# A change to a kernel

A Trainium2 kernel in Tile. Each change is traced through the code before it is run; then its result is given, and at the end why.

## The inputs

The reference program's inputs, by name, type and shape:

~~~text
x: float32 [4, 128, 64, 64]
L0_conv_Wq: float32 [128, 128]
L0_conv_bq: float32 [128]
L0_conv_Wk: float32 [128, 128]
L0_conv_bk: float32 [128]
L0_conv_Wv: float32 [128, 128]
L0_conv_bv: float32 [128]
L1_conv_weightsxx: float32 [64, 64, 5]
L1_conv_weightsidentity: float32 [64, 64, 6]
L1_conv_XhatXhat: float32 [128, 128, 5, 5]
L1_conv_identity: float32 [128, 128, 1, 1]
L1_conv_indsxx: int32 [5, 5]
L1_conv_indsidentity: int32 [5, 5]
L2_conv_Wx: float32 [128, 128]
L2_conv_bx: float32 [128]
L2_conv_Wp: float32 [128, 128]
L2_conv_bp: float32 [128]
L2_conv_f_conv_w: float32 [64, 4]
L2_conv_f_conv_b: float32 [64]
L2_conv_f_Wd: float32 [64, 64]
L2_conv_f_bd: float32 [64]
L2_conv_f_WB: float32 [64, 64]
L2_conv_f_WC: float32 [64, 64]
L2_conv_f_Alog: float32 [64, 64]
L2_conv_f_D: float32 [64]
L2_conv_r_conv_w: float32 [64, 4]
L2_conv_r_conv_b: float32 [64]
L2_conv_r_Wd: float32 [64, 64]
L2_conv_r_bd: float32 [64]
L2_conv_r_WB: float32 [64, 64]
L2_conv_r_WC: float32 [64, 64]
L2_conv_r_Alog: float32 [64, 64]
L2_conv_r_D: float32 [64]
L3_conv_offset_w1: float32 [128, 128, 3, 3]
L3_conv_offset_b1: float32 [128]
L3_conv_offset_w2: float32 [18, 128, 1, 1]
L3_conv_offset_b2: float32 [18]
L3_conv_main_w: float32 [128, 128, 3, 3]
L3_conv_main_b: float32 [128]
~~~

## The kernel

This version passes the check below. Parts that the changes do not touch are left out, as marked.

~~~python
from contextlib import ExitStack
from itertools import chain
import concourse.bass as bass
import concourse.tile as tile
from concourse import mybir
from concourse._compat import with_exitstack
from concourse.masks import make_identity
F32 = mybir.dt.float32
I32 = mybir.dt.int32
AF = mybir.ActivationFunctionType
ALU = mybir.AluOpType
AX = mybir.AxisListType
PSUM = bass.MemoryType.PSUM
DRAM = bass.MemoryType.DRAM
P = 128
GROUPS = 32
GN_EPS = 1e-5
CH = 1024
MM = 512
HALF = P // 2
PAD = 2
Z_LOW, Z_HIGH = 1e-25, 1e25
PRODUCT, HOP, SLOT, PACE, ENDPACE, AHEAD = 0.86, 1.7, 0.7, 2.8, 1.5, 4
BQ, BK, BX, BP, CONVB, BD, DSKIP, MAINB, CONVW, ALOG = 0, 1, 2, 3, 4, 5, 6, 7, 8, 12
# ... lines 25 to 41 left out
):
    nc = tc.nc
    B, C, H, W = x.shape
    L = H * W
    NCH = L // CH
    NST = vecs.shape[1] - ALOG
    KC = 4
    SG, NI = 32, P // 32
    NTAP = xhat.shape[1]
    HP, WP = H + 2 * PAD, W + 2 * PAD
    NJT = L // P
    NM = L // MM
    TPM = MM // P
    RPM = MM // W
    scale = float(C) ** -0.5
    xf = x.rearrange("b c h w -> b c (h w)")
    of = out.rearrange("b c h w -> b c (h w)")
    const = ctx.enter_context(tc.tile_pool(name="const", bufs=1))
    small = ctx.enter_context(tc.tile_pool(name="small", bufs=2))
    dram = ctx.enter_context(tc.tile_pool(name="dram", bufs=2, space=DRAM))
    ps = ctx.enter_context(tc.tile_pool(name="ps", bufs=1, space=PSUM))
    pools, ready = {}, set()
    more = None
    def bank(tag, name):
        return pools.get(tag, ps).tile([P, MM], F32, tag=tag, name=name)
    vec = const.tile([P, ALOG + NST], F32, name="vec")
    nc.scalar.dma_start(vec, vecs)
    wv = const.tile([P, C], F32, name="wv")
    nc.scalar.dma_start(wv, mats[:, 2, :])
    lower = ExitStack()
    pools["big"] = lower.enter_context(tc.tile_pool(name="big", bufs=1))
    pools["bg"] = lower.enter_context(tc.tile_pool(name="bg", bufs=2))
    setup = ExitStack()
    early = setup.enter_context(tc.tile_pool(name="early", bufs=1))
    wm = early.tile([P, 4, C], F32, name="wm")
    nc.scalar.dma_start(wm, mats[:, :4, :])
    wback = const.tile([P, 2, C], F32, name="wback")
# ... lines 79 to 81 left out
    ident = const.tile([P, P], F32, name="ident")
    make_identity(nc, ident)
    ones = const.tile([P, P], F32, name="ones")
    nc.gpsimd.memset(ones, 1.0)
    mhalf = const.tile([P, 1], F32, name="mhalf")
    nc.gpsimd.memset(mhalf, -0.5)
    gcols = const.tile([P, 2, 32], F32, name="gcols")
    nc.gpsimd.memset(gcols, 0.0)
    gsz = C // GROUPS
    def col(i):
        return vec[:, i : i + 1]
    ssm_sb = early.tile([P, 3, HALF], F32, name="ssm_sb")
    nc.scalar.dma_start(ssm_sb, ssm)
    bdiag = const.tile([P, 3, C], F32, name="bdiag")
# ... lines 96 to 99 left out
    NK, NQ = P // SG, NST // NI
    a_neg = const.tile([P, NK * NQ], F32, name="a_neg")
    every = early.tile([P, NK, NQ, NI], F32, name="every")
# ... lines 103 to 108 left out
    sel = const.tile([P, SG], F32, name="sel")
    skip = const.tile([P, P], F32, name="skip")
    wqk = const.tile([P, C], F32, name="wqk")
    bqk = const.tile([P, 1], F32, name="bqk")
    bv_c = const.tile([P, 1], F32, name="bv_c")
    nc.scalar.dma_start(bv_c, bv.rearrange("o c -> c o"))
    with tc.tile_pool(name="qk", bufs=1) as tmp:
        wt = tmp.tile([P, 2, C], F32, name="wt")
# ... lines 117 to 126 left out
    zall = const.tile([P, B * NJT], F32, name="zall")
    zsel = const.tile([P, 1], F32, name="zsel")
    nc.vector.tensor_reduce(zsel, ident[:, 0:P:32], AX.X, ALU.add)
    wtap = const.tile([P, KC, C], F32, name="wtap")
    edge = const.tile([P, KC - 1], F32, name="edge")
    cbias = small.tile([P, 1], F32, tag="cbias", bufs=1, name="cbias")
    hbias = const.tile([P, 1], F32, name="hbias")
    def scan_constants():
# ... lines 135 to 150 left out
        mine = early.tile([P, NI], F32, name="mine")
# ... lines 152 to 167 left out
    SUM12, SUM34, HSUM, HDIF = 5, 6, 7, 8
    LSUM, LDIF = 9, 12
    cs = const.tile([P, 15, C], F32, name="cs")
    m3 = cs[:, : main_w.shape[1], :]
    kept = dram.tile([P, NTAP, C], F32, tag="kept", bufs=1, name="kept")
    kept_sums = dram.tile([P, 10, C], F32, tag="kept_s", bufs=1, name="kept_sums")
    def build_conv_weights(tmp, cw):
        taps5 = cw
        xx_sb = tmp.tile([P, NTAP, C], F32, name="xx_sb")
        nc.sync.dma_start(xx_sb, xhat)
        id_sb = tmp.tile([P, C], F32, name="id_sb")
        nc.sync.dma_start(id_sb, identity)
        picked = tmp.tile([P, 2, NTAP, C // 2], F32, name="picked")
        for n, (which, table, inds) in enumerate((("xx", wxx, indsxx), ("id", wid, indsid))):
# ... lines 182 to 185 left out
            tab = tmp.tile([P, nr, oc], F32, name=f"tab{which}")
            nc.sync.dma_start(tab, table)
            ii = tmp.tile([P, NTAP], I32, name=f"ii{which}")
            nc.sync.dma_start(ii, inds.to_broadcast([P, NTAP]))
            fi = tmp.tile([P, NTAP], F32, name=f"fi{which}")
            nc.vector.tensor_copy(fi, ii)
            ng = tmp.tile([P, NTAP], F32, name=f"ng{which}")
# ... lines 193 to 195 left out
            for r in range(nr):
                hit = tmp.tile([P, NTAP], F32, name=f"hit{which}{r}")
# ... lines 198 to 207 left out
            def every(ap):
                return ap.rearrange("p k (o t) -> p k o t", t=2)[:, :NTAP, :, t]
# ... lines 210 to 222 left out
    ASIZE, VSIZE = HP * (W + PAD) + PAD, (H + 2) * (W + 2) + PAD
    def large(n, name):
        return pools["big"].tile([P, ASIZE], F32, tag=f"A{n % 2}", name=name)
    shared = {}
    def exchange(b):
        if b not in shared:
            shared[b] = shared.get(b - 1)
            if shared[b] is None:
                shared[b] = pools["big"].tile([P, L], F32, tag="xt", name="exchange")
        return shared[b]
    NRING = 8
    gn_work = const.tile([P, 2, 2 * 32], F32, name="gn_work")
    gn_sums = const.tile([P, 2, 32 // gsz], F32, name="gn_sums")
    def stats_tile(name):
        return small.tile([P, NM, 6], F32, tag=f"gn_st{name[0]}", name=f"st_{name}")
    class Sums:
        def __init__(self, name):
            self.sums = small.tile([P, 2, NM], F32, tag=f"gn_su{name[0]}", name=f"su_{name}")
            self.away = small.tile([P, 1], F32, tag=f"gn_aw{name[0]}", name=f"aw_{name}")
            self.begun = False
        def sum(self, i):
            return self.sums[:, 0, i : i + 1]
        def squares(self, i, x, pixel):
            if not self.begun:
                nc.scalar.activation(self.away, pixel, AF.Identity, scale=-1.0)
                self.begun = True
            out = junk if len(x.shape) == 2 else junk.rearrange("p (h w) -> p h w", w=W)
            nc.scalar.activation(
                out, x, AF.Square, bias=self.away, accum_out=self.sums[:, 1, i : i + 1]
            )
        def aggregate(self):
            total = gn_sums[:, 0, 0:2]
            nc.vector.tensor_reduce(total, self.sums, AX.X, ALU.add)
            nc.vector.tensor_scalar(gcols[:, :, 0], total, 1.0 / L, None, ALU.mult)
            nc.vector.tensor_tensor(self.away, gcols[:, 0, 0:1], self.away, ALU.add)
            nc.vector.scalar_tensor_tensor(
                gcols[:, 1, 0:1], self.away, self.away, gcols[:, 1, 0:1], ALU.mult, ALU.subtract
            )
    junk = const.tile([P, MM], mybir.dt.bfloat16, name="junk")
    def group_norm(st, name):
        def tile(tag, *shape):
            return small.tile([P, *shape], F32, tag=f"gn_{tag}", name=f"{tag}_{name}")
# ... lines 265 to 269 left out
        turned, after = gn_work[:, 0], gn_work[:, 1]
# ... lines 271 to 277 left out
        total = gn_sums[:, 0]
        nc.vector.tensor_reduce(total, means, AX.X, ALU.add)
        wide = total.unsqueeze(2).to_broadcast([P, 32 // gsz, gsz])
# ... lines 281 to 284 left out
        total = gn_sums[:, 1]
        nc.vector.tensor_reduce(total, means, AX.X, ALU.add)
        wide = total.unsqueeze(2).to_broadcast([P, 32 // gsz, gsz])
# ... lines 288 to 295 left out
    def normalise(dst, src, gn):
        nc.scalar.activation(dst, src, AF.Identity, scale=gn[0], bias=gn[1])
    def attention_start(b, xn):
# ... lines 299 to 305 left out
        v = pools["big"].tile([P, VSIZE], F32, tag="V", name=f"v_{b}")
        v = v[:, : NJT * C].rearrange("p (j c) -> p j c", c=C)
        pvs = {}
        def piece(i):
            cut = bass.ts(i, L // 4)
            normalise(xn[:, cut], xn[:, cut], gn)
        def keys(i):
            tag = "saz"[i % 3] if b == 0 else "s" if i < 3 else ("s", "s2")[i % 2]
            pvs[i] = bank(tag, f"pv_{b}_{i}").rearrange("p (t c) -> p t c", c=C)
            for t in range(TPM):
                nc.tensor.matmul(
                    pvs[i][:, t, :], xn[:, bass.ts(i * TPM + t, P)], wv, start=True, stop=True
                )
        def take(i):
            nc.scalar.copy(v[:, i * TPM : (i + 1) * TPM, :], pvs.pop(i))
# ... lines 321 to 335 left out
    def attention(b, xs, xn, v, st, safe, loads):
        ring = exchange(b).rearrange("p (r m) -> p r m", m=MM)
        later = {}
        rq, acc, zp, mb = {}, {}, {}, {}
        N = NM * NJT
        def after(u, n, f, *args):
            later.setdefault(u + n, []).append((f, args))
        def queries(blk):
            pr = bank("s", f"pr_{b}_{blk}")
            nc.tensor.matmul(pr, wqk, xn[:, bass.ts(blk, MM)], start=True, stop=True)
            rq[blk] = pools["bg"].tile([P, MM], F32, tag="r", name=f"r_{b}_{blk}")
            nc.scalar.activation(rq[blk], pr, AF.Identity, bias=bqk)
        def row_max(blk):
            part = small.tile([P, TPM, NM], F32, tag="part", name=f"part_{b}_{blk}")
# ... lines 350 to 357 left out
            m = small.tile([P, TPM], F32, tag="rmax", name=f"rmax_{b}_{blk}")
# ... lines 359 to 361 left out
            mb[blk] = pools["bg"].tile([P, MM], F32, tag="w", bufs=4, name=f"mb_{b}_{blk}")
            nc.scalar.copy(mb[blk], pb)
        def spread(dst, cols):
            for t in range(TPM):
                nc.tensor.matmul(
                    dst[:, bass.ts(t, P)], cols[:, t : t + 1].to_broadcast([P, P]), ident,
                    start=True, stop=True,
                )
        def scores(u):
            blk, j = divmod(u, NJT)
            sc = bank(("s", "s2")[u % 2], f"sc_{b}_{u}")
            nc.tensor.matmul(sc, xn[:, bass.ts(j, P)], rq[blk], start=True, stop=True)
            pt = ring[:, u % NRING, :]
            if safe:
                nc.vector.tensor_tensor(pt, sc, mb[blk], ALU.subtract)
                nc.scalar.activation(pt, pt, AF.Exp)
            else:
                nc.scalar.activation(pt, sc, AF.Exp)
        def values(u):
            blk, j = divmod(u, NJT)
            if j == 0:
                acc[blk] = bank("a", f"acc_{b}_{blk}")
            nc.tensor.matmul(
                acc[blk], v[:, j, :], ring[:, u % NRING, :], start=j == 0, stop=j == NJT - 1
            )
        due = []
        def sums_due(u):
            beside = "collected" in ready
            ready.discard("collected")
            if due and due[0][1] <= u and (beside or u >= due[0][2]):
                sums(due.pop(0)[0])
                return PRODUCT
            return 0.0
        def sums(u):
            blk, j = divmod(u, NJT)
            if j == 3:
                zp[blk] = bank("z", f"zp_{b}_{blk}")
            for g in range(4):
                nc.tensor.matmul(
                    zp[blk][g * 32 : (g + 1) * 32, :], ones[:, :32],
                    ring[:, (u - 3 + g) % NRING, :], start=j == 3, stop=j == NJT - 1,
                    tile_position=(0, g * 32), skip_group_check=True,
                )
# ... lines 405 to 407 left out
        def side_sums(u):
            blk, j = divmod(u, NJT)
            eng, e = (nc.vector, nc.gpsimd)[j % 2], "dp"[j % 2]
            if j < 2:
                sides[blk, e] = fill.tile([P, MM], F32, tag=f"side{e}", name=f"side{e}_{blk}")
                eng.tensor_copy(sides[blk, e], ring[:, u % NRING, :])
            else:
                s = sides[blk, e]
                eng.tensor_tensor(s, s, ring[:, u % NRING, :], ALU.add)
        def evict_sums(blk):
            zs = None
            if not fill:
                zs = pools["bg"].tile([P, MM], F32, tag="zs", bufs=1, name=f"zs_{b}_{blk}")
                nc.scalar.copy(zs, zp.pop(blk))
            state[blk] = None, zs
        def evict(blk):
            raw = pools["bg"].tile([P, MM], F32, tag="raw", bufs=1, name=f"raw_{b}_{blk}")
            nc.scalar.copy(raw, acc.pop(blk))
            state[blk] = raw, state[blk][1]
# ... lines 427 to 439 left out
        def invert(blk):
            raw, pz = state[blk]
            z = zall[:, b * NJT + blk * TPM : b * NJT + (blk + 1) * TPM]
            nc.vector.tensor_copy(z, pz[:, :TPM])
            zr = small.tile([P, TPM], F32, tag="zr", name=f"zr_{b}_{blk}")
            nc.vector.reciprocal(zr, z)
            state[blk] = raw, zr
        def widen_out(blk):
            raw, zr = state[blk]
            pb = bank("z", f"pzb_{b}_{blk}")
            spread(pb, zr)
            state[blk] = raw, pb
        def settle(blk):
            raw, pb = state.pop(blk)
            cut = bass.ts(blk, MM)
            nc.vector.tensor_tensor(pb, raw, pb, ALU.mult)
            nc.vector.scalar_tensor_tensor(
                xs[:, cut], pb, bv_c, xs[:, cut], ALU.add, ALU.add, accum_out=st.sum(blk)
            )
            st.squares(blk, xs[:, cut], xs[:, 0:1])
# ... lines 460 to 462 left out
        HELD = 4
# ... lines 464 to 499 left out
        def taps_to(n):
            k = MM // C
            to = ring[:, n, :].rearrange("p (k c) -> p k c", c=C)
            part = kept[:, n * k : min((n + 1) * k, NTAP), :]
            if not fill and part.shape[1]:
                nc.sync.dma_start(to[:, : part.shape[1], :], part)
        values(N - 4)
        yield PRODUCT
        while due:
            sums(due.pop(0)[0])
            yield PRODUCT
        for n in range(NRING - 4):
            taps_to(n)
        if not fill:
            sums(N - 1)
            yield PRODUCT
        taps_to(NRING - 4)
        evict_sums(blk)
        values(N - 3)
        taps_to(NRING - 3)
        yield PRODUCT
        turn(blk)
        values(N - 2)
        taps_to(NRING - 2)
        yield PRODUCT
        invert(blk)
        values(N - 1)
        widen_out(blk)
        evict(blk)
        yield PRODUCT
        settle(blk)
        ready.add((b, "attended"))
        if b > 0:
            ready.add("convolving")
    def conv(b, xs, tag, st, weights, k, finish, name, residual=False):
# ... lines 535 to 537 left out
        xp = pools["big"].tile([P, size], F32, tag=tag, name=f"xp{name}_{b}")
# ... lines 539 to 542 left out
        nc.gpsimd.memset(xp[:, pad : hp - pad, wp - pad :], 0.0)
        gn = yield from group_norm(st, f"{name}{b}")
        xh = xs.rearrange("p (h w) -> p h w", w=W)
        def piece(i):
            h0, h1 = i * H // 4, (i + 1) * H // 4
            normalise(xp[:, pad + h0 : pad + h1, pad : pad + W], xh[:, h0:h1, :], gn)
        piece(0)
        yield HOP / 2
        piece(1)
        done = None
        for i in range(NM):
            if i < 2:
                piece(2 + i)
            acc = bank("saz"[i % 3], f"pc{name}_{b}_{i}")
            for t in range(k * k):
                dy, dx = divmod(t, k)
                y = i * RPM + dy
                nc.tensor.matmul(
                    acc.rearrange("p (r w) -> p r w", w=W), weights[:, t, :],
                    xp[:, y : y + RPM, dx : dx + W],
                    start=t == 0, stop=t == k * k - 1 and not residual,
                )
                if t == 2 and done is not None:
                    finish(*done)
                if t % 3 == 2:
                    yield 3 * PRODUCT
            if residual:
                nc.tensor.matmul(acc, ident, xs[:, bass.ts(i, MM)], start=False, stop=True)
            yield PRODUCT
            done = i, acc
        yield HOP
        finish(*done)
    def last_weights():
        half, above = cs[:, LSUM : LSUM + 3, :], cs[:, LDIF : LDIF + 3, :]
        nc.vector.tensor_tensor(half, m3[:, 0:3, :], m3[:, 6:9, :], ALU.add)
        nc.vector.tensor_scalar(half, half, 0.5, None, ALU.mult)
        nc.vector.scalar_tensor_tensor(above, m3[:, 3:6, :], -0.5, half, ALU.mult, ALU.add)
        nc.vector.scalar_tensor_tensor(half, m3[:, 3:6, :], 0.5, half, ALU.mult, ALU.add)
    def conv_last(b, xs, st, finish):
        CK = CH // W // 2
        xp = pools["big"].tile([P, VSIZE], F32, tag="V", name=f"xpl_{b}")
        rows = xp[:, : (H + 2) * W].rearrange("p (h w) -> p h w", w=W)
        nc.gpsimd.memset(rows[:, 0, :], 0.0)
        nc.gpsimd.memset(rows[:, H + 1, :], 0.0)
        gn = yield from group_norm(st, f"m{b}")
        xh = xs.rearrange("p (h w) -> p h w", w=W)
        def flat(t):
            return t.rearrange("p (h w) -> p h w", w=W)
        def piece(c):
            h0, h1 = 2 * CK * c + (c > 0), min(2 * CK * (c + 1) + 1, H)
            normalise(rows[:, 1 + h0 : 1 + h1, :], xh[:, h0:h1, :], gn)
        combined = {}
        def combine(c):
            d = [rows[:, 2 * CK * c + k : 2 * CK * (c + 1) + k - 1 : 2, :] for k in range(4)]
            made = []
            for eng, pairs in (
                (nc.gpsimd, ((2, 1, ALU.subtract), (3, 1, ALU.subtract))),
                (nc.vector, ((1, 2, ALU.add), (0, 2, ALU.subtract))),
            ):
                two = pools["hc"].tile([P, CH], F32, tag="hc", name=f"cb_{b}_{c}_{len(made)}")
                for n, (i, j, op) in enumerate(pairs):
                    made.append(flat(two[:, bass.ts(n, MM)]))
                    eng.tensor_tensor(made[-1], d[i], d[j], op)
            combined[c] = made
        def banks_of(c):
            if c % 2:
                return [bank(tag, f"pl{tag}_{b}_{c}") for tag in "sazy"]
            two = [
                pools["wide"].tile([P, CH], F32, tag="da", bufs=2, name=f"pl{n}_{b}_{c}")
                for n in range(2)
            ]
            return [t[:, bass.ts(h, MM)] for t in two for h in range(2)]
        def products(acc, view, w):
            for n, dx in enumerate((1, 0, 2)):
                to = slice(max(1 - dx, 0), W - max(dx - 1, 0))
                of_ = slice(max(dx - 1, 0), W - max(1 - dx, 0))
                nc.tensor.matmul(
                    flat(acc)[:, :, to], cs[:, w + dx, :], view[:, :, of_],
                    start=n == 0, stop=n == 2, skip_group_check=True,
                )
        def part(c, y):
            return xs[:, bass.ts(c, CH)].rearrange("p (h t w) -> p h t w", t=2, w=W)[:, :, y, :]
        piece(0)
# ... lines 626 to 628 left out
        for c in range(NCH):
            t_, o_, s_, e_ = banks_of(c)
            diff, odd, total, even = combined.pop(c)
            products(t_, diff, LDIF)
            products(s_, total, LSUM)
            products(e_, even, 0)
            products(o_, odd, 6)
# ... lines 636 to 638 left out
            ts_ = pools["bg"].tile([P, MM], F32, tag="w", bufs=4, name=f"t_{b}_{c}")
            nc.scalar.copy(ts_, t_)
            nc.gpsimd.tensor_tensor(part(c, 0), part(c, 0), flat(ts_), ALU.add)
            nc.gpsimd.tensor_tensor(part(c, 1), part(c, 1), flat(ts_), ALU.subtract)
            for y, own in enumerate((e_, o_)):
                nc.vector.scalar_tensor_tensor(
                    part(c, y), flat(s_), col(MAINB), part(c, y), ALU.add, ALU.add
                )
            for y, own in enumerate((e_, o_)):
                nc.vector.tensor_tensor(part(c, y), flat(own), part(c, y), ALU.add)
            finish(c)
            yield HOP
    def more_weights(cw, to):
        w = [cw[:, n * 5 : (n + 1) * 5, :] for n in range(3)]
        half, dif = to[:, 0], to[:, 1]
        nc.vector.tensor_tensor(half, w[0], w[2], ALU.add)
        yield HOP
        nc.vector.tensor_scalar(half, half, 0.5, None, ALU.mult)
        yield HOP
        nc.vector.scalar_tensor_tensor(dif, w[1], -0.5, half, ALU.mult, ALU.add)
        yield HOP
        nc.vector.scalar_tensor_tensor(half, w[1], 0.5, half, ALU.mult, ALU.add)
        yield HOP
    def conv_pairs(b, xs, tag, st, st2, lean):
        NP, CK = H // 2, CH // W // 2
        WQ = W + PAD
# ... lines 665 to 669 left out
        nc.gpsimd.memset(rows[:, PAD : HP - PAD, :PAD], 0.0)
        gn = yield from group_norm(st, f"e{b}")
        diffs = pools["big"].tile([P, VSIZE], F32, tag="V", name=f"df_{b}")
        nc.gpsimd.memset(diffs[:, 2 * (NP + 1) * WQ :], 0.0)
        def by_rows(t, n):
            return [t[:, o : o + n * WQ].rearrange("p (h w) -> p h w", w=WQ) for o in (0, PAD)]
        def piece(i):
            h0, h1 = i * H // 4, (i + 1) * H // 4
            normalise(rows[:, PAD + h0 : PAD + h1, PAD:], xh[:, h0:h1, :], gn)
        def odd(j, n):
            nc.gpsimd.tensor_tensor(
                diffs[:, j * WQ : (j + n) * WQ].rearrange("p (h w) -> p h w", w=WQ),
                rows[:, 2 * j + 1 : 2 * (j + n) : 2, :], rows[:, 2 * j + 2 : 2 * (j + n) + 1 : 2, :],
                ALU.subtract,
            )
        def even(j, n):
            at = (NP + j) * WQ
            nc.gpsimd.tensor_tensor(
                diffs[:, at : at + n * WQ].rearrange("p (h w) -> p h w", w=WQ),
                rows[:, 2 * j + 1 : 2 * (j + n) : 2, :], rows[:, 2 * j : 2 * (j + n) - 1 : 2, :],
                ALU.subtract,
            )
        wide = pools.get("fill") if not lean else None
        if wide:
            NC = NP * WQ + PAD
            combos = wide.tile([P, 3, NC], F32, tag="combos", bufs=1, name="combos")
            nc.gpsimd.memset(combos[:, :, NP * WQ :], 0.0)
            views = [by_rows(combos[:, n, :], NP) for n in range(3)]
        def combine(j, n):
            for m, (p, q, op) in enumerate(
                ((1, 2, ALU.add), (0, 2, ALU.subtract), (3, 1, ALU.subtract))
            ):
                a, b_ = (rows[:, 2 * j + r : 2 * (j + n) + r - 1 : 2, :] for r in (p, q))
                nc.vector.tensor_tensor(views[m][0][:, j : j + n, :], a, b_, op)
        def differences(i):
            last = i == 3
            if wide:
                combine(8 * i, 8)
            odd(8 * i, 8 + last)
            even(8 * i + 1, 8 + last)
        padded, differ = by_rows(xp, HP), by_rows(diffs, 2 * (NP + 1))
        def image(r, dx):
            late = dx // PAD > 0
            dx -= late * PAD
            return padded[late][:, r : r + 2 * CK - 1 : 2, dx : dx + W]
        def diff(r, dx):
            late = dx // PAD > 0
            dx -= late * PAD
            return differ[late][:, r : r + CK, dx : dx + W]
        def combo(n):
            def view(r, dx):
                late = dx // PAD > 0
                dx -= late * PAD
                return views[n][late][:, r : r + CK, dx : dx + W]
            return view
        def chunk(t, c, y):
            v = t[:, bass.ts(c, CH)].rearrange("p (h t w) -> p h t w", t=2, w=W)
            return v[:, :, y, :]
        def flat(t):
            return t.rearrange("p (h w) -> p h w", w=W)
        piece(0)
        yield HOP / 2
        piece(1)
        differences(0)
        K5 = 5
        steps, done = [], None
        taps5 = more[0] if wide else exchange(b)[:, : NTAP * C].rearrange("p (k c) -> p k c", c=C)
        def matrix(w, dx):
            if w < SUM12:
                return taps5[:, w * K5 + dx, :]
            if w < HSUM:
                return cs[:, (w - SUM12) * K5 + dx, :]
            return more[1][:, w - HSUM, dx, :]
        def add(c, y, acc):
            i = 2 * c + y
            nc.vector.scalar_tensor_tensor(
                chunk(xs, c, y), flat(acc), 1.0, chunk(xs, c, y), ALU.mult, ALU.add,
                accum_out=st2.sum(i),
            )
            st2.squares(i, chunk(xs, c, y), xs[:, 0:1])
        for c in range(L // CH):
            j = c * CK
            if c < 2:
                piece(2 + c)
            if c < 3:
                differences(c + 1)
            accs = [
                (bank("s", f"pq_{b}_{c}"), ((SUM12, image, 2 * j + 2), (SUM34, image, 2 * j + 4))),
                (bank("a", f"pe0_{b}_{c}"),
                 ((0, image, 2 * j), (1, diff, j), (3, diff, j + 1))),
                (bank("z", f"pe1_{b}_{c}"),
                 ((0, image, 2 * j + 1), (2, diff, NP + j + 1), (4, diff, NP + j + 2))),
            ]
            if wide:
                total, first, last = (combo(n) for n in range(3))
                accs = [
                    (accs[0][0], (accs[0][1][1], (HSUM, total, j))),
                    (bank("y", f"pm_{b}_{c}"), ((HDIF, diff, j),)),
                    (accs[1][0], ((0, first, j), (3, diff, j + 1))),
                    (accs[2][0], ((2, last, j), (4, diff, NP + j + 2))),
                ]
            for n, (acc, parts) in enumerate(accs):
                k, total = 0, len(parts) * K5
                for w, view, r in parts:
                    for dx in range(K5):
                        k += 1
                        nc.tensor.matmul(
                            flat(acc), matrix(w, dx), view(r, dx),
                            start=k == 1, stop=k == total and (n == 0 or not lean),
                        )
                        if k == 3 and done is not None:
                            done()
                            done = None
                        if k % 3 == 0:
                            yield 3 * PRODUCT
                if n == 0:
                    qs = pools["bg"].tile([P, MM], F32, tag="w", bufs=4, name=f"q_{b}_{c}")
                    def done(acc=acc, qs=qs, c=c):
                        nc.scalar.copy(qs, acc)
                        for y in range(0 if lean else 2):
                            nc.gpsimd.tensor_tensor(
                                chunk(xs, c, y), chunk(xs, c, y), flat(qs), ALU.add
                            )
                    yield PRODUCT
                elif wide and n == 1:
                    def done(acc=acc, c=c):
                        for y, op in enumerate((ALU.subtract, ALU.add)):
                            nc.vector.tensor_tensor(
                                chunk(xs, c, y), chunk(xs, c, y), flat(acc), op
                            )
                else:
                    if lean:
                        nc.tensor.matmul(acc, ident, qs, start=False, stop=True)
                        yield PRODUCT
                    def done(acc=acc, c=c, y=n - len(accs) + 2):
                        add(c, y, acc)
        yield HOP
        done()
        ready.add((b, "convolved"))
        ready.discard("convolving")
        while b > 0 and "wide" in pools:
            yield HOP
    def scan_prep(b, xs, st, mats4):
        bc, dd, dxd, xcd, xsd = mats4
        pad = KC - 1
        xn = pools["big"].tile([P, VSIZE], F32, tag="V", name=f"xn2_{b}")
        nc.gpsimd.memset(xn[:, :pad], 0.0)
        nc.gpsimd.memset(xn[:, pad + L : 2 * pad + L], 0.0)
        gn = yield from group_norm(st, f"s{b}")
        def piece(*chunks):
            for i in chunks:
                cut = slice(i * MM, (i + 1) * MM)
                normalise(xn[:, pad + cut.start : pad + cut.stop], xs[:, cut], gn)
            for i in {i // 2 for i in chunks if i % 2}:
                nc.sync.dma_start(xsd[:, bass.ts(i, CH)], xs[:, bass.ts(i, CH)])
        piece(0)
        piece(NM - 1)
        yield HOP
        return scan_operands(b, xn, mats4, piece)
    def scan_operands(b, xn, mats4, piece):
        bc, dd, dxd, xcd, xsd = mats4
        pad = KC - 1
        EVERY = 5
# ... lines 833 to 835 left out
        def taps(i, *ks):
            if ks[0] == 0:
                pts[i] = bank(ring["pt", i], f"pt_{b}_{i}")
            pt = pts[i]
            t = i * MM
            for k in ks:
                lo = L + 2 * pad - 1 - k - t - (MM - 1)
                views = (xn[:, t + k : t + k + MM], xn[:, lo : lo + MM][:, ::-1])
                for d, view in enumerate(views):
                    r = slice(d * HALF, (d + 1) * HALF)
                    nc.tensor.matmul(
                        pt[r, :], wtap[:, k, r], view,
                        start=k == 0, stop=k == KC - 1,
                        tile_position=(0, d * HALF), skip_group_check=True,
                    )
                    if i == 0 and k == 0:
                        nc.tensor.matmul(
                            pt[r, : pad], ident[:, r], edge, start=False, stop=False,
                            tile_position=(0, d * HALF), skip_group_check=True,
                        )
        def halves(i):
            pt = pts.pop(i)
            if b > 0:
                nc.scalar.activation(xc[:, bass.ts(i, MM)], pt, AF.Identity, scale=0.5, bias=hbias)
            else:
                nc.vector.tensor_scalar(xc[:, bass.ts(i, MM)], pt, 0.5, hbias, ALU.mult, ALU.add)
            ths[i] = pt if b > 0 else pools["bg"].tile(
                [P, MM], F32, tag="w", bufs=4, name=f"th_{b}_{i}"
            )
            nc.scalar.activation(ths[i], pt, AF.Tanh, scale=0.5, bias=hbias)
        def silu(i):
            cut = bass.ts(i, MM)
            nc.vector.scalar_tensor_tensor(
                xc[:, cut], ths.pop(i), 1.0, xc[:, cut], ALU.add, ALU.mult
            )
            if i % 2:
                c = i // 2
                nc.sync.dma_start(xcd[c], xc[:, bass.ts(c, CH)])
        def product(i, m, tag):
            pb = bank(tag, f"pb{m}_{b}_{i}")
            nc.tensor.matmul(pb, bdiag[:, m, :], xc[:, bass.ts(i, MM)], start=True, stop=True)
            return pb
        def row(i, m):
            bs = pools["bg"].tile([P, MM], F32, tag="w", bufs=4, name=f"bs{m}_{b}_{i}")
            (nc.scalar.copy if m == 1 or b > 0 else nc.vector.tensor_copy)(bs, pbs.pop((i, m)))
            c, h = divmod(i, CH // MM)
            nc.sync.dma_start(bc[m - 1][c][:, bass.ts(h, MM)], bs)
        def softplus(i):
            pz = pzs[i]
            nc.scalar.activation(delta[:, bass.ts(i, MM)], pz, AF.Relu, bias=col(BD))
            nc.scalar.activation(pz, pz, AF.Abs, bias=col(BD))
        def digits(i):
            cut = bass.ts(i, MM)
            pz, u = pzs.pop(i), us[i]
            nc.vector.scalar_tensor_tensor(pz, u, 1.0, pz, ALU.subtract, ALU.subtract)
            nc.vector.tensor_tensor(delta[:, cut], delta[:, cut], pz, ALU.subtract)
        def join(c):
            for i in range(c * CH // MM, (c + 1) * CH // MM):
                cut = bass.ts(i, MM)
                eng = nc.vector if b > 0 and c >= NCH // 2 else nc.gpsimd
                eng.tensor_tensor(delta[:, cut], delta[:, cut], us.pop(i), ALU.add)
            nc.sync.dma_start(dd[c], delta[:, bass.ts(c, CH)])
        def drives(c):
            cut = bass.ts(c, CH)
            nc.gpsimd.tensor_tensor(xc[:, cut], delta[:, cut], xc[:, cut], ALU.mult)
            nc.sync.dma_start(dxd[c], xc[:, cut])
        def delta_product(i):
            pzs[i] = product(i, 0, ring["pz", i])
        def row_product(i, m):
            pbs[i, m] = product(i, m, "a")
        def exp(i):
            nc.scalar.activation(pzs[i], pzs[i], AF.Exp, scale=-1.0)
            tag = ("r", "r", "raw", "zs")[i % 4]
            us[i] = pools["bg"].tile(
                [P, MM], F32, tag=tag, bufs=2 if tag == "r" else 1, name=f"u1_{b}_{i}"
            )
            nc.scalar.activation(us[i], pzs[i], AF.Identity, bias=ones[:, 0:1])
        def logs(i, j):
            for n in range(i, j):
                nc.scalar.activation(us[n], us[n], AF.Ln)
# ... lines 916 to 918 left out
        slots = {}
        def at(slot, f, *args):
            slots.setdefault(slot, []).append((f, args))
# ... lines 922 to 935 left out
        PER = CH // MM
# ... lines 937 to 958 left out
    KG = NK // 2
    TICKS = NCH * 2 * NQ * KG
    def scan_core(mats4, ynds, before, widen, result):
# ... lines 962 to 964 left out
        ]
        rows, rep, dbs, hcs, hold, yacc, xcs, last = {}, {}, {}, {}, {}, {}, {}, {}
        das = {}
        pooled = {}
        def to_pool(i):
            if i not in pooled:
                n = i % 5
                pooled[i] = (
                    i % 3 == 2 if "wide" in pools
                    else n == 1 if "drives" in ready
                    else n % 2 == 0 if "operands" in ready else n % 2 == 1
                )
            return pooled[i]
        def at(i):
            b, c, d, q, g = ticks[i]
            n = (d * KG + g) * NQ + q
            return slice(n, n + 1)
        def load(i):
            b, c, d, q, g = ticks[i]
            (bmat, cmat), dd, dxd, xcd, _ = mats4[b]
            if q == 0:
                assert (b, "operands", c) in ready
                for name, src in (("de", dd), ("dx", dxd)):
                    t = pools["rep"].tile([P, CH], F32, tag=name, name=f"{name}_{b}_{c}_{d}_{g}")
# ... lines 989 to 992 left out
            if g == 0:
                for name, src in (("b", bmat), ("c", cmat)):
                    t = pools["rows"].tile([P, CH], F32, tag=name, name=f"{name}r_{b}_{c}_{d}_{q}")
# ... lines 996 to 998 left out
            if d == 0 and q == NQ - 2 and g == 0:
                xcs[b, c] = pools["rows"].tile([P, CH], F32, tag="xc", bufs=1, name=f"xcr_{b}_{c}")
                nc.sync.dma_start(xcs[b, c], xcd[c])
        def decay(i, h):
            b, c, d, q, g = ticks[i]
            if h == 0:
                das[i] = []
            elif "wide" in pools:
                return
            size = CH if "wide" in pools else MM
            pool = pools.get("wide") or pools["s2"]
            da = pool.tile([P, size], F32, tag="da", bufs=2 if size == CH else 3, name=f"da_{i}_{h}")
            das[i].append(da)
# ... lines 1012 to 1014 left out
        def drive(i):
            b, c, d, q, g = ticks[i]
            dbs[i] = pools["rows"].tile([P, CH], F32, tag="db", name=f"db_{i}")
            nc.gpsimd.tensor_tensor(dbs[i], rep["dx", b, c, d, g], rows["b", b, c, d, q], ALU.mult)
        def recur(i):
            b, c, d, q, g = ticks[i]
            hc = pools["hc"].tile([P, CH], F32, tag="hc", name=f"hc_{i}")
            db, before = dbs.pop(i), 0.0 if c == 0 else last[b][:, at(i)]
            size = CH // len(das[i])
            for n, da in enumerate(das.pop(i)):
                cut = bass.ts(n, size)
                h = hc[:, cut] if to_pool(i) else da
                nc.vector.tensor_tensor_scan(h, da, db[:, cut], before, ALU.mult, ALU.add)
                before = h[:, size - 1 : size]
                if not to_pool(i):
                    nc.vector.tensor_tensor(
                        hc[:, cut], h, rows["c", b, c, d, q][:, cut], ALU.mult
                    )
            hcs[i], hold[i] = hc, before
        def keep(i):
            b, c, d, q, g = ticks[i]
            if i not in hold:
                return
            end = hold.pop(i)
            if b not in last:
                last[b] = small.tile([P, NK * NQ], F32, tag="last", name=f"last_{b}")
            if c + 1 < NCH:
                nc.scalar.copy(last[b][:, at(i)], end)
        def weigh(i):
            b, c, d, q, g = ticks[i]
            if to_pool(i):
                nc.gpsimd.tensor_tensor(hcs[i], hcs[i], rows["c", b, c, d, q], ALU.mult)
        def collect(i):
# ... lines 1048 to 1085 left out
            ys = pools["bg"].tile([P, MM], F32, tag="ys", name=f"ys_{b}_{c}_{d}")
# ... lines 1087 to 1090 left out
        def do(step, i, *args):
            if 0 <= i < n:
                step(i, *args)
# ... lines 1094 to 1112 left out
    def scan_end(b, xs, st, yt, pieces):
        for i in pieces:
            cut = bass.ts(i, MM)
            po = bank("saz"[i % 3], f"po_{b}_{i}")
            nc.tensor.matmul(po, ident, xs[:, cut], start=True, stop=False)
            nc.tensor.matmul(po, wback[:, i % 2, :], yt[:, cut], start=False, stop=True)
            yield 2 * PRODUCT
            nc.scalar.activation(
                xs[:, cut], po, AF.Identity, bias=col(BP), accum_out=st.sum(i)
            )
            yield PRODUCT
            st.squares(i, xs[:, cut], xs[:, i * MM : i * MM + 1])
    def program(safe):
# ... lines 1126 to 1131 left out
        def load(tile, b):
            for c in range(NCH):
                nc.sync.dma_start(tile[:, bass.ts(c, CH)], xf[b][:, bass.ts(c, CH)])
                yield 0.0
        def start(b, after=0):
            while b > 0 and (b - 1, "read") not in ready:
                yield 0.0
            for _ in range(after):
                yield 0.0
            xn = large(b, f"x_{b}")[:, :L]
            yield from load(xn, b)
            for _ in range(after):
                yield 0.0
            return (yield from attention_start(b, xn))
        def front(b, xn, v):
# ... lines 1147 to 1153 left out
            def mat(name):
                return dram.tile([NCH, P, CH], F32, tag=name, name=f"{name}_{b}")
            mats4[b] = (
                [mat("bm"), mat("cm")], mat("dd"), mat("dxd"), mat("xcd"),
                dram.tile([P, L], F32, tag="xsd", bufs=B, name=f"xsd_{b}"),
            )
            ynds[b] = dram.tile([NM, P, MM], F32, tag="ynd", bufs=B, name=f"ynd_{b}")
# ... lines 1161 to 1165 left out
        def stage(b, pieces, done):
            if b not in ends:
                xs = pools["big"].tile([P, L], F32, tag=("xt", "A0")[b % 2], name=f"xt_{b}")
# ... lines 1169 to 1179 left out
        def end(b, pieces):
            xs, st, yt = ends[b]
            yield from scan_end(b, xs, st, yt, pieces)
        def back(b):
            xs, st, _ = ends[b]
            def put(i, acc):
                cut = bass.ts(i, MM)
                to = pools["bg"].tile([P, MM], F32, tag="w", bufs=4, name=f"o_{b}_{i}")
                nc.scalar.activation(to, acc, AF.Identity, bias=col(MAINB))
                nc.sync.dma_start(of[b][:, cut], to)
# ... lines 1190 to 1196 left out
        def both(*gens):
            gens, last = list(gens), None
            while gens:
                for g in list(gens):
                    try:
                        yield next(g)
                    except StopIteration as stop:
                        gens.remove(g)
                        last = stop.value if stop.value is not None else last
            return last
        PER = CH // MM
        inner, last = range(PER, NM - PER), range(NM - PER, NM)
# ... lines 1209 to 1221 left out
        with ExitStack() as es, tc.manual_schedule():
            if safe:
                pools["big"] = es.enter_context(tc.tile_pool(name="big_safe", bufs=1))
                pools["bg"] = es.enter_context(tc.tile_pool(name="bg_safe", bufs=2))
            banks = es.enter_context(ExitStack())
            pools["s2"] = banks.enter_context(tc.tile_pool(name=f"narrow{safe}", bufs=1, space=PSUM))
            pools.pop("wide", None)
            turns = []
            def widen():
                wide = (B - 1, "all") in ready or "convolving" in ready
                def swap():
                    old, new = ("s2", "wide") if wide else ("wide", "s2")
                    banks.close()
                    del pools[old]
                    turns.append(new)
                    pools[new] = banks.enter_context(
                        tc.tile_pool(name=f"{new}{safe}_{len(turns)}", bufs=1, space=PSUM)
                    )
                return swap if wide != ("wide" in pools) else None
            work = images()
            if not safe:
                with tc.tile_pool(name="fill", bufs=2) as pools["fill"]:
                    while not (0, "begun") in ready:
                        next(work)
                    more = [
                        pools["fill"].tile([P, NTAP, C], F32, tag="taps", bufs=1, name="taps"),
                        pools["fill"].tile([P, 2, 5, C], F32, tag="more", bufs=1, name="more"),
                    ]
                    with tc.tile_pool(name="tables", bufs=1) as tmp:
# ... lines 1251 to 1257 left out
            pools["rep"] = es.enter_context(tc.tile_pool(name=f"rep{safe}", bufs=3))
            pools["rows"] = es.enter_context(tc.tile_pool(name=f"rows{safe}", bufs=3))
            pools["hc"] = es.enter_context(tc.tile_pool(name=f"hc{safe}", bufs=8))
            pace = PACE
            def before(b):
                nonlocal pace
                while (b, "operands", 0) not in ready:
                    next(work)
                if b + 1 == B:
                    pace = ENDPACE
            def result():
                while (B - 1, "staged") not in ready:
                    next(work, None)
                return ends[B - 1][2]
# ... lines 1272 to 1288 left out
    fit = small.tile([P, B * NJT], F32, tag="fit", bufs=1, name="fit")
# ... lines 1290 to 1292 left out
    fits = small.tile([P, 1], F32, tag="fits", bufs=1, name="fits")
    nc.vector.tensor_reduce(fits, fit, AX.X, ALU.add)
    out_of_range = small.tile([P, 1], I32, tag="oor", bufs=1, name="out_of_range")
# ... lines 1296 to 1304 left out
    def both(name):
        return np.concatenate([np.asarray(i[f"{l2}f_{name}"]), np.asarray(i[f"{l2}r_{name}"])])
    def c_of(a):
        return np.asarray(a).reshape(P, -1)
# ... lines 1309 to 1311 left out
    def radial(a):
        return np.repeat(np.asarray(a).transpose(1, 2, 0), 2, axis=0)
    def taps(a):
        a = np.asarray(a)
        return a.transpose(1, 2, 3, 0).reshape(a.shape[1], -1, a.shape[0])
# ... lines 1317 to 1331 left out
def kernel(**inputs):
# ... lines 1333 to 1337 left out
    args = [
        nc.dram_tensor(k, v.shape, mybir.dt.from_np(v.dtype), kind="ExternalInput").ap()
# ... lines 1340 to 1342 left out
    args.append(nc.dram_tensor("out_0_dram", shape, F32, kind="ExternalOutput").ap())
# ... lines 1344 to 1348 left out
~~~

## The check

Each version is built for the chip and then run in the instruction-level simulator with its race detector on. The run must end, and the outputs must be finite and agree with the reference within bounds. A version can fail by a data race, a semaphore race, a deadlock, NaN or inf, wrong values, a read of memory that it has not written, or a refusal by the build. The simulator fills memory that was never written with NaN and refuses most reads of bytes that still belong to an earlier tile. Tile gives a tile its slot at its first write; tiles of one tag take their slots in the order in which the code first writes them, while other ready work may be reordered; a deadlock over slots is found when the kernel is built. The race detector takes semaphore waits and drains, with what follows from them, as order. Queue order serves between TensorE's matmuls and transposes, except in the row-tile case below; on another engine it does not order a compute instruction's write after an earlier compute instruction's read, whatever the distance. It also counts as data races, when nothing orders them, two engines on one PSUM bank and 32-partition quadrant, reads included; two matmuls from different row tiles of one tiling mode into one bank and quadrant; and two Pool instructions in which different Q7 cores both read or both write the same 16 partitions, the cores being counted from each operand's start partition. A wait on an engine's compute instruction covers its earlier compute instructions. Most reads of SBUF or PSUM bytes last written under another tensor's name are refused, padding included.

## Change 1, to the kernel above

~~~diff
--- before.py
+++ after.py
@@ -732,7 +732,7 @@
         piece(1)
         differences(0)
         K5 = 5
-        steps, done = [], None
+        done = None
         taps5 = more[0] if wide else exchange(b)[:, : NTAP * C].rearrange("p (k c) -> p k c", c=C)
         def matrix(w, dx):
             if w < SUM12:
@@ -747,60 +747,91 @@
                 accum_out=st2.sum(i),
             )
             st2.squares(i, chunk(xs, c, y), xs[:, 0:1])
-        for c in range(L // CH):
-            j = c * CK
+        def advance(c):
             if c < 2:
                 piece(2 + c)
             if c < 3:
                 differences(c + 1)
+        def group(acc, parts, begun=False):
+            nonlocal done
+            k, of_all = 0, len(parts) * K5
+            for w, view, r in parts:
+                for dx in range(K5):
+                    k += 1
+                    nc.tensor.matmul(
+                        flat(acc), matrix(w, dx), view(r, dx),
+                        start=k == 1 and not begun, stop=k == of_all, skip_group_check=lean,
+                    )
+                    if k == 3 and done is not None:
+                        done()
+                        done = None
+                    if k % 3 == 0:
+                        yield 3 * PRODUCT
+        NCK, held, owns = L // CH, {}, {}
+        def shared_of(c):
+            j = c * CK
+            held[c] = bank("saz"[2 * c % 3], f"pq_{b}_{c}")
+            yield from group(
+                held[c], ((SUM12, image, 2 * j + 2), (SUM34, image, 2 * j + 4))
+            )
+        def second_of(c):
+            nonlocal done
+            j, acc = c * CK, held.pop(c)
+            yield from group(
+                acc, ((0, image, 2 * j + 1), (2, diff, NP + j + 1), (4, diff, NP + j + 2)), True
+            )
+            done = lambda: add(c, 1, acc)
+        def first_of(c):
+            nonlocal done
+            j, acc = c * CK, owns.pop(c)
+            yield from group(
+                acc, ((0, image, 2 * j), (1, diff, j), (3, diff, j + 1)), True
+            )
+            done = lambda: add(c, 0, acc)
+        def part(c):
+            owns[c] = bank("saz"[(2 * c + 1) % 3], f"pe0_{b}_{c}")
+            nc.scalar.copy(owns[c], held[c])
+        for c in range(NCK + 1 if lean else 0):
+            if c < NCK:
+                advance(c)
+                yield from shared_of(c)
+                done = lambda c=c: part(c)
+            if c > 0:
+                yield from second_of(c - 1)
+            else:
+                yield HOP
+                done()
+                done = None
+            if c < NCK:
+                yield from first_of(c)
+        for c in range(0 if lean else NCK):
+            j = c * CK
+            advance(c)
+            total, first, last = (combo(n) for n in range(3))
             accs = [
-                (bank("s", f"pq_{b}_{c}"), ((SUM12, image, 2 * j + 2), (SUM34, image, 2 * j + 4))),
-                (bank("a", f"pe0_{b}_{c}"),
-                 ((0, image, 2 * j), (1, diff, j), (3, diff, j + 1))),
-                (bank("z", f"pe1_{b}_{c}"),
-                 ((0, image, 2 * j + 1), (2, diff, NP + j + 1), (4, diff, NP + j + 2))),
+                (bank("s", f"pq_{b}_{c}"), ((SUM34, image, 2 * j + 4), (HSUM, total, j))),
+                (bank("y", f"pm_{b}_{c}"), ((HDIF, diff, j),)),
+                (bank("a", f"pe0_{b}_{c}"), ((0, first, j), (3, diff, j + 1))),
+                (bank("z", f"pe1_{b}_{c}"), ((2, last, j), (4, diff, NP + j + 2))),
             ]
-            if wide:
-                total, first, last = (combo(n) for n in range(3))
-                accs = [
-                    (accs[0][0], (accs[0][1][1], (HSUM, total, j))),
-                    (bank("y", f"pm_{b}_{c}"), ((HDIF, diff, j),)),
-                    (accs[1][0], ((0, first, j), (3, diff, j + 1))),
-                    (accs[2][0], ((2, last, j), (4, diff, NP + j + 2))),
-                ]
             for n, (acc, parts) in enumerate(accs):
-                k, total = 0, len(parts) * K5
-                for w, view, r in parts:
-                    for dx in range(K5):
-                        k += 1
-                        nc.tensor.matmul(
-                            flat(acc), matrix(w, dx), view(r, dx),
-                            start=k == 1, stop=k == total and (n == 0 or not lean),
-                        )
-                        if k == 3 and done is not None:
-                            done()
-                            done = None
-                        if k % 3 == 0:
-                            yield 3 * PRODUCT
+                yield from group(acc, parts)
                 if n == 0:
                     qs = pools["bg"].tile([P, MM], F32, tag="w", bufs=4, name=f"q_{b}_{c}")
                     def done(acc=acc, qs=qs, c=c):
                         nc.scalar.copy(qs, acc)
-                        for y in range(0 if lean else 2):
+                        for y in range(2):
                             nc.gpsimd.tensor_tensor(
                                 chunk(xs, c, y), chunk(xs, c, y), flat(qs), ALU.add
                             )
                     yield PRODUCT
-                elif wide and n == 1:
+                elif n == 1:
                     def done(acc=acc, c=c):
                         for y, op in enumerate((ALU.subtract, ALU.add)):
                             nc.vector.tensor_tensor(
                                 chunk(xs, c, y), chunk(xs, c, y), flat(acc), op
                             )
                 else:
-                    if lean:
-                        nc.tensor.matmul(acc, ident, qs, start=False, stop=True)
-                        yield PRODUCT
                     def done(acc=acc, c=c, y=n - len(accs) + 2):
                         add(c, y, acc)
         yield HOP
~~~

### Trace

1. Hunks in order.
 - Hunk 1: `steps, done = [], None` becomes `done = None`. No buffer is touched.
 - Hunk 2a: the `piece` and `differences` calls move into `advance(c)`. They touch `rows`, `diffs` and, when `wide` is set, `combos`.
 - Hunk 2b: `group(acc, parts, begun)` issues the matmuls. The start flag is dropped when `begun`, and `skip_group_check=lean` is new.
 - Hunk 2c: `shared_of`, `second_of`, `first_of` and `part` form the lean path. PSUM tags are `"saz"[2 * c % 3]` for `held[c]` and `"saz"[(2 * c + 1) % 3]` for `owns[c]`. ScalarE copies PSUM to PSUM.
 - Hunk 2d: the non-lean path always uses four accumulators (tags s, y, a, z) and `combo`.
 - Hunk 2e: the `ident` times `qs` matmul and the lean `qs` tile (SBUF tag `w`) go away.

2. Sizes. `differences` takes 8 pair rows for each of four pieces, so NP = 32 and H = 64. Four chunks of CH = 1024 then give L = 4096, W = 64, CK = 8 and NCK = 4. `flat(acc)` is 8 by 64 = 512 fp32, exactly one bank.

3. Sums. The old lean path gave each row parity its own product plus `qs`, the shared sum. The new path adds the five-tap products for y=1 onto `held[c]` itself and those for y=0 onto its copy. The part lists (`2 * j + 1`, `NP + j + 1`, `NP + j + 2` for the second; `2 * j`, `j`, `j + 1` for the first) match the old ones. `add` gets y=1 and y=0 respectively. The arithmetic agrees, provided the copy is taken before `held[c]` grows. `part(c)` is called in `second_of(c - 1)`, and `second_of(c)` comes a trip later, so that holds.

4. Can a matmul without start add onto ScalarE data? The Trainium skill's PSUM page says that ScalarE writes leave the written-bits alone, and that such a matmul adds where a bit is set and overwrites where it is clear. For `held[c]`, the first matmul of `shared_of` has start and covers all 512 columns on 128 partitions, so every bit is set. For `owns[1]`, `owns[2]` and `owns[3]` (tags s, z, a), the preceding user of the bank is `held[0]`, `held[1]` or `held[2]`, also fully set. `owns[0]` takes tag a. The last printed user of that tag in attention is `acc[blk]`, whose matmuls write 512 columns. `spread` clears the bits of all but its last 128 columns, but in `widen_out` it uses tag z. Lines of `group_norm` and `row_max` are left out, so `owns[0]` is settled only as far as the printed code goes.

5. Operands. `nc.scalar.copy(owns[c], held[c])` is fp32 from PSUM to PSUM on ScalarE, a legal read and write, in different banks: s to a for c=0, z to s for c=1. `acc` in the lambdas is local to each generator call. `done = lambda c=c: part(c)` binds c, and `done` is a nonlocal shared with `group`. No stale name appears.

6. Liveness of the three banks, trip c=0. `shared_of(0)` puts `held[0]` in tag s. `part(0)` puts `owns[0]` in tag a, called after `yield HOP`. `first_of(0)` runs 15 matmuls on a, then `done = add(0, 0)`.

7. Trip c=1. `shared_of(1)` has 2 mod 3 = 2, so `held[1]` is in z. At its third matmul, `add(0, 0)` reads `owns[0]` for the last time, and a becomes free. Next `done = part(1)`, and `second_of(0)` begins on `held[0]`, tag s. After its third matmul, `group` calls `part(1)`: `bank("saz"[(2 * c + 1) % 3])` with c=1 gives 3 mod 3 = 0, tag s. That is the tag of `held[0]`, on which matmuls 4 to 15 are still to be written, followed by `add(0, 1)`. The `ps` pool has `bufs=1`. The free bank is a, but the copy asks for s.

8. Is this a coincidence of c=1? `held[c-1]` has index 2c-2, congruent to 2c+1 mod 3, which is the index of `owns[c]`. For c=2, `held[1]` and `owns[2]` are both z; for c=3, `held[2]` and `owns[3]` are both a. Trips 1, 2 and 3 all collide.

9. What must happen before the copy into `owns[1]`? The slot of `held[0]` is released only after all its accessors, the last being the VectorE op in `add(0, 1)`. That call is `done` from the end of `second_of(0)` and is issued at the third matmul of `first_of(1)`. Those three matmuls write `owns[1]` and themselves wait for the copy. In written order the chain is copy, matmuls 4 to 15 on `held[0]`, three matmuls on `owns[1]`, `add(0, 1)`; the copy needs the last of these.

10. Could the engines get past this by running separately? Counting this generator alone, TensorE finishes matmuls 4 to 15, VectorE runs the add, and ScalarE then copies: no cycle among these few. But the generator yields `3 * PRODUCT` between them and the scan is interleaved. `decay` tiles must be written before `tensor_tensor_scan` on VectorE reads them. The printed text shows `keep` on ScalarE, while the writer of `da` is in left-out lines. If ScalarE makes it, as an exponential requires, then an `exp` queued behind the blocked copy holds back a VectorE scan queued ahead of `add(0, 1)`, which closes a cycle of engine queues. The whole program also stands under `tc.manual_schedule()`, which points to the written order being kept; in that order the slot is never released.

11. Could the builder instead let both tiles use the bank at once, giving wrong values or a race? The slot comes only after release, and the release depends on every accessor, so the overlap becomes a wait and not a clobber.

12. Non-lean path. With `wide` unset, `combo(n)` would meet an undefined `views`. Whether a call has `lean` false without the `fill` pool lies in the lines left out of `images` and `front`. The removed branch served that case, so this stays a lesser risk. With `wide` set, the four accumulators equal the old list.

13. Weighing. The removed `qs` tile only takes one user off tag `w`, and the sums and written-bits hold up. The slot request for `owns[c]` while `held[c-1]` still has twelve matmuls and one read to come occurs on trips 1, 2 and 3. It needs a release written later, behind matmuls that wait on the copy. The forecast is a deadlock over PSUM slots, found at the build; the remaining doubt is whether scheduling could defer the copy past other work.

Verdict before the run: it deadlocks (chance of passing: 12 in 100).

### Result

The version deadlocked.

~~~text
DeadlockException: Deadlock detected!
Tile db_206_7375 (needed by I-7376, InstTensorTensor from kernel.py::1049) is waiting for a slot of tag 'db' of pool 'rowsFalse' (bufs=3); all of that tag's slots are held by db_203_7327, db_204_7344, db_205_7366.
Tile cr_0_3_0_8_7385 (needed by I-7386, InstDMACopy from kernel.py::1028) is waiting for a slot of tag 'c' of pool 'rowsFalse' (bufs=3); all of that tag's slots are held by cr_0_3_0_5_7295, cr_0_3_0_6_7325, cr_0_3_0_7_7361.
Tile pe0_1_1_7342 (needed by I-7343, InstTensorCopy from kernel.py::793) is waiting for a slot of tag 's' of pool 'ps' (bufs=1); all of that tag's slots are held by pq_1_0_7180.
If the tiles on a line above must be live at the same time, raise bufs= for their tag or give some of them another tag.
  line 1375, in kernel: with tile.TileContext(nc) as tc:
~~~

## Trying a fix

Steps 7 and 8: pe0_1_1 is owns[1] of b=1, pq_1_0 is held[0], both tag 's' of 'ps', bufs=1. The db and cr waits likely follow. At part(c), held[c-1] and held[c] both live, so held must alternate, leaving owns the third bank.

~~~diff
--- before.py
+++ after.py
@@ -771,5 +771,5 @@
         def shared_of(c):
             j = c * CK
-            held[c] = bank("saz"[2 * c % 3], f"pq_{b}_{c}")
+            held[c] = bank("sz"[c % 2], f"pq_{b}_{c}")
             yield from group(
                 held[c], ((SUM12, image, 2 * j + 2), (SUM34, image, 2 * j + 4))
@@ -790,5 +790,5 @@
             done = lambda: add(c, 0, acc)
         def part(c):
-            owns[c] = bank("saz"[(2 * c + 1) % 3], f"pe0_{b}_{c}")
+            owns[c] = bank("a", f"pe0_{b}_{c}")
             nc.scalar.copy(owns[c], held[c])
         for c in range(NCK + 1 if lean else 0):
~~~

In written order add(c-1, 0) frees 'a' during shared_of(c), before part(c) asks for it, and add(c-1, 1) frees the other tag during first_of(c), before held[c+1]. No slot is added. The written-bits of 'a' under owns[0] still rest partly on left-out lines of group_norm; wrong values there are the main risk, beside a race that the deadlock hid. The later owns tiles inherit bits that owns[0] sets. Chance of passing: 77 in 100.

The patched version passed the check.

The run confirms the new tags for this check, not on a chip, where the patched version was not run. The two edits were not tested apart. The patch cures the fault: each bank's last user is now written before its next request, without a further slot. It keeps the seeded sums of the change and gives up the rotation of `owns`, so each later copy waits for `add(c-1, 0)` to leave `a`. No other printed place needs mending.

## Why change 1 failed

A slot goes to a tile at its first write, as the check's text says, and is free only after its last user. A request written before that last user can therefore stop the build once other work queues behind it. Before the change the lean path gave each accumulator a fixed tag, asked for again only in the next chunk, after its reader was written; the shared sum crossed over in the SBUF tile `qs`.

On a chip. The build stops while the instructions are being ordered, so no program exists and nothing reaches a chip.

The trace in hindsight. Steps 7 and 8 decided it. Step 13's release "behind matmuls that wait on the copy" holds for the written order only and is no dependency: the three matmuls on `owns[1]` are on TensorE, and `add(0, 1)` on VectorE uses none of their output. Step 9's "the copy needs the last of these" is true of the slot, but closes no cycle by itself, as step 10 found. Step 3's "`part(c)` is called in `second_of(c - 1)`" fails for c=0, where the `else` branch calls `done()`; the copy still comes first. Step 10 rested on left-out lines of `decay` and a guess about `tc.manual_schedule()`; the stuck `db` slots make its queue cycle likely. Its "in that order the slot is never released" does not follow: the message shows slots held by `db_205_7366` and `cr_0_3_0_7_7361`, numbered after the waiting copy I-7343, so other engines went on past it, and here it was likely a cycle through the queues that stopped the build. Step 12's doubt over `views` applies to the patched version too and did not stop it. The written-bits of `owns[0]` from step 4 did not make it fail either.

To carry over. When tags are rotated by an index formula and work is deferred through a call such as `done`, list for each trip the tiles that hold the requested tag's slots. Check that the last user of one of them is written before the new tile's first write. Where it is written later, the build need not fail: look for a cycle, in which that last user waits, through data, slots or an engine's queue, for something behind the new tile's first write.
